# Running expert counts per tile across GpSimd and VectorE, with rank, gather, scatter and second-norm steps reordered

A Trainium2 kernel in raw Bass, reviewed for correctness before it was run.

## The reference

~~~python
import numpy as np
import jax
import jax.numpy as jnp
def _softmax(x, axis=-1):
    return jax.nn.softmax(x, axis=axis)
def _gelu(x):
    return jax.nn.gelu(x, approximate=True)
def _silu(x):
    return jax.nn.silu(x)
def _sigmoid(x):
    return jax.nn.sigmoid(x)
def _layernorm(x, axis=-1, eps=1e-05):
    m = jnp.mean(x, axis=axis, keepdims=True)
    v = jnp.var(x, axis=axis, keepdims=True)
    return (x - m) / jnp.sqrt(v + eps)
def _scatter_add(tgt, idx, src, axis=0):
    return tgt.at[idx].add(src)
def _segment_sum(src, seg, n):
    return jax.ops.segment_sum(src, seg, n)
kernel_name = 'mk_vit_tower_cls_d1_tok_img768_r4_b87bd7'
def setup_inputs(seed: int=0):
    np.random.seed(seed)
    _w = jnp.asarray
    def _rec_inputs():
        import jax
        import jax.numpy as jnp
        _rk = jax.random.key(seed)
        x = -0.000348323 + 0.999952 * jax.random.normal(jax.random.fold_in(_rk, 1), (16, 3, 96, 96), jnp.float32)
        cls_tok = 0.02 * jax.random.normal(jax.random.fold_in(_rk, 5), (1, 1, 192), jnp.float32)
        return (x, cls_tok)
    x, cls_tok = _rec_inputs()
    def _L0_tok_setup():
        import jax, jax.numpy as jnp
        import numpy as np
        PATCH = 16
        SHIFT = 1
        EPS = 1e-05
        def _shift_image(x, dy, dx):
            B, C, H, W = x.shape
            padded = jnp.pad(x, ((0, 0), (0, 0), (max(0, dy), max(0, -dy)), (max(0, dx), max(0, -dx))))
            return padded[:, :, max(0, -dy):max(0, -dy) + H, max(0, -dx):max(0, -dx) + W]
        key = jax.random.key(seed)
        k1, k2, k3 = jax.random.split(key, 3)
        B, C, H, Wd = (32, 3, 96, 96)
        dim = 192
        in_dim = 15 * PATCH * PATCH
        x = jax.random.normal(k1, (B, C, H, Wd), dtype=jnp.float32)
        W = jax.random.normal(k2, (in_dim, dim), dtype=jnp.float32) * (1.0 / np.sqrt(in_dim))
        b = jax.random.normal(k3, (dim,), dtype=jnp.float32) * 0.02
        gamma = jnp.ones((dim,), dtype=jnp.float32)
        beta = jnp.zeros((dim,), dtype=jnp.float32)
        return {'x': x, 'W': W, 'b': b, 'gamma': gamma, 'beta': beta}
    _L0_tok_all = _L0_tok_setup()
    _L0_tok_in = {k: v for k, v in _L0_tok_all.items() if k in ('W', 'b', 'gamma', 'beta')}
    del _L0_tok_all
    def _L0_attn_setup():
        import jax, jax.numpy as jnp
        import numpy as np
        B, N, C, H = (8, 256, 192, 12)
        D = C // H
        SCALE = D ** (-0.5)
        key = jax.random.key(seed)
        ks = jax.random.split(key, 5)
        s = lambda k, sh, fan: jax.random.normal(k, sh, jnp.float32) * fan ** (-0.5)
        return {'x': jax.random.normal(ks[0], (B, N, C), jnp.float32), 'w_qkv': s(ks[1], (C, 3 * C), C), 'b_qkv': jnp.zeros((3 * C,), jnp.float32), 'w_l': s(ks[2], (H, H), H), 'b_l': jnp.zeros((H,), jnp.float32), 'w_w': s(ks[3], (H, H), H), 'b_w': jnp.zeros((H,), jnp.float32), 'w_proj': s(ks[4], (C, C), C), 'b_proj': jnp.zeros((C,), jnp.float32)}
    _L0_attn_all = _L0_attn_setup()
    _L0_attn_in = {k: v for k, v in _L0_attn_all.items() if k in ('w_qkv', 'b_qkv', 'w_l', 'b_l', 'w_w', 'b_w', 'w_proj', 'b_proj')}
    del _L0_attn_all
    def _L0_ffn_setup():
        import jax, jax.numpy as jnp
        import numpy as np
        DECAY = 0.9
        EPS = 0.01
        TOP_K = 2
        key = jax.random.key(seed)
        k1, k2, k3, k4 = jax.random.split(key, 4)
        B, S, H, I, E = (4, 512, 192, 512, 8)
        return {'hidden_states': jax.random.normal(k1, (B, S, H), jnp.float32), 'router_w': jax.random.normal(k2, (E, H), jnp.float32) * 0.02, 'w1': jax.random.normal(k3, (E, I, H), jnp.float32) * 0.02, 'w2': jax.random.normal(k4, (E, H, I), jnp.float32) * 0.02}
    _L0_ffn_all = _L0_ffn_setup()
    _L0_ffn_in = {k: v for k, v in _L0_ffn_all.items() if k in ('router_w', 'w1', 'w2')}
    del _L0_ffn_all
    return {'x': x, 'cls_tok': cls_tok, 'L0_tok_W': _L0_tok_in['W'], 'L0_tok_b': _L0_tok_in['b'], 'L0_tok_gamma': _L0_tok_in['gamma'], 'L0_tok_beta': _L0_tok_in['beta'], 'L0_attn_w_qkv': _L0_attn_in['w_qkv'], 'L0_attn_b_qkv': _L0_attn_in['b_qkv'], 'L0_attn_w_l': _L0_attn_in['w_l'], 'L0_attn_b_l': _L0_attn_in['b_l'], 'L0_attn_w_w': _L0_attn_in['w_w'], 'L0_attn_b_w': _L0_attn_in['b_w'], 'L0_attn_w_proj': _L0_attn_in['w_proj'], 'L0_attn_b_proj': _L0_attn_in['b_proj'], 'L0_ffn_router_w': _L0_ffn_in['router_w'], 'L0_ffn_w1': _L0_ffn_in['w1'], 'L0_ffn_w2': _L0_ffn_in['w2']}
def reference(x, cls_tok, L0_tok_W, L0_tok_b, L0_tok_gamma, L0_tok_beta, L0_attn_w_qkv, L0_attn_b_qkv, L0_attn_w_l, L0_attn_b_l, L0_attn_w_w, L0_attn_b_w, L0_attn_w_proj, L0_attn_b_proj, L0_ffn_router_w, L0_ffn_w1, L0_ffn_w2):
    import jax
    import jax.numpy as jnp
    def _L0_tok_ref(x, W, b, gamma, beta):
        import jax, jax.numpy as jnp
        import numpy as np
        PATCH = 16
        SHIFT = 1
        EPS = 1e-05
        def _shift_image(x, dy, dx):
            B, C, H, W = x.shape
            padded = jnp.pad(x, ((0, 0), (0, 0), (max(0, dy), max(0, -dy)), (max(0, dx), max(0, -dx))))
            return padded[:, :, max(0, -dy):max(0, -dy) + H, max(0, -dx):max(0, -dx) + W]
        s = SHIFT
        x_cat = jnp.concatenate([x, _shift_image(x, -s, -s), _shift_image(x, -s, +s), _shift_image(x, +s, -s), _shift_image(x, +s, +s)], axis=1)
        B, C, H, Wd = x_cat.shape
        P = PATCH
        nh, nw = (H // P, Wd // P)
        patches = x_cat.reshape(B, C, nh, P, nw, P)
        patches = patches.transpose(0, 2, 4, 1, 3, 5)
        patches = patches.reshape(B, nh * nw, C * P * P)
        out = jnp.einsum('bnd,de->bne', patches, W) + b
        mu = jnp.mean(out, axis=-1, keepdims=True)
        var = jnp.mean(jnp.square(out - mu), axis=-1, keepdims=True)
        out = (out - mu) * jax.lax.rsqrt(var + EPS) * gamma + beta
        return out
    def _L0_attn_ref(x, w_qkv, b_qkv, w_l, b_l, w_w, b_w, w_proj, b_proj):
        import jax, jax.numpy as jnp
        import numpy as np
        B, N, C, H = (8, 256, 192, 12)
        D = C // H
        SCALE = D ** (-0.5)
        Bq, Nq, Cq = x.shape
        qkv = (x @ w_qkv + b_qkv).reshape(Bq, Nq, 3, H, D).transpose(2, 0, 3, 1, 4)
        q, k, v = (qkv[0] * SCALE, qkv[1], qkv[2])
        attn = jnp.einsum('bhnd,bhmd->bhnm', q, k)
        attn = jnp.einsum('bhnm,hg->bgnm', attn, w_l) + b_l[None, :, None, None]
        attn = jax.nn.softmax(attn, axis=-1)
        attn = jnp.einsum('bhnm,hg->bgnm', attn, w_w) + b_w[None, :, None, None]
        out = jnp.einsum('bhnm,bhmd->bnhd', attn, v).reshape(Bq, Nq, Cq)
        return out @ w_proj + b_proj
    def _L0_ffn_ref(hidden_states, router_w, w1, w2):
        import jax, jax.numpy as jnp
        import numpy as np
        DECAY = 0.9
        EPS = 0.01
        TOP_K = 2
        B, S, H = hidden_states.shape
        E = router_w.shape[0]
        flat = hidden_states.reshape(B * S, H)
        logits = flat @ router_w.T
        probs = jax.nn.softmax(logits, axis=-1)
        topk_probs, topk_idx = jax.lax.top_k(probs, TOP_K)
        importance = jax.lax.stop_gradient(probs).sum(axis=0)
        running = jnp.ones((E,), dtype=flat.dtype)
        blended = running + (1.0 - DECAY) * (importance - running)
        running = blended + EPS
        balance = running[topk_idx]
        balanced = topk_probs / balance
        balanced = balanced / balanced.sum(axis=-1, keepdims=True)
        h = jnp.einsum('th,eih->tei', flat, w1)
        h = jax.nn.silu(h)
        outs = jnp.einsum('tei,ehi->teh', h, w2)
        sel = jnp.take_along_axis(outs, topk_idx[:, :, None], axis=1)
        combined = (sel * balanced[..., None]).sum(axis=1)
        return combined.reshape(B, S, H)
    h = _L0_tok_ref(x, L0_tok_W, L0_tok_b, L0_tok_gamma, L0_tok_beta)
    h = jnp.concatenate([jnp.broadcast_to(cls_tok, (h.shape[0], 1, h.shape[2])), h], axis=1)
    h = h + _L0_attn_ref(_layernorm(h, axis=-1), L0_attn_w_qkv, L0_attn_b_qkv, L0_attn_w_l, L0_attn_b_l, L0_attn_w_w, L0_attn_b_w, L0_attn_w_proj, L0_attn_b_proj)
    h = h + _L0_ffn_ref(_layernorm(h, axis=-1), L0_ffn_router_w, L0_ffn_w1, L0_ffn_w2)
    return h
_drawn_inputs = setup_inputs
def setup_inputs(seed=0):
    import zlib
    import numpy as np
    out = dict(_drawn_inputs(seed))
    spreads = {'L0_tok_gamma': (1.0, 0.2),
     'L0_tok_beta': (0.0, 0.1),
     'L0_attn_b_qkv': (0.0, 0.1),
     'L0_attn_b_l': (0.0, 0.1),
     'L0_attn_b_w': (0.0, 0.1),
     'L0_attn_b_proj': (0.0, 0.1)}
    factors = {}
    for name, (base, spread) in spreads.items():
        noise = np.random.default_rng([zlib.crc32(name.encode()), seed]).standard_normal(out[name].shape)
        drawn = base * np.exp(spread * noise) if base else spread * noise
        out[name] = jnp.asarray(drawn.astype(out[name].dtype))
    for name, factor in factors.items():
        out[name] = (out[name] * factor).astype(out[name].dtype)
    return out
~~~

## The kernel before

This version passed the check below.

Parts that the change does not touch are left out, as marked.

~~~python
from contextlib import ExitStack
import concourse.bass as bass
from concourse import mybir
F32 = mybir.dt.float32
U32 = mybir.dt.uint32
I32 = mybir.dt.int32
ALU = mybir.AluOpType
ACT = mybir.ActivationFunctionType
AX = mybir.AxisListType
P = 128
IMAGES = 16
SIDE = 96
PATCH = 16
GRID = SIDE // PATCH
TOK = GRID * GRID + 1
T = IMAGES * TOK
TILES = -(-T // P)
TP = TILES * P
TAIL = T - (TILES - 1) * P
C = 192
HC = C // 2
HEADS = 12
DH = C // HEADS
SCALE = DH ** -0.5
EXPERTS = 8
INNER = 512
IC = INNER // P
TOPK = 2
FIXED = EXPERTS
SLOTS = (TOPK * T - EXPERTS) // P + EXPERTS
LOOSE = SLOTS - FIXED
LATE = 3
SENT = SLOTS - LATE
GATHERED = 2
REGION = TILES * P
SPARE = EXPERTS * REGION
NOID = 4 * TILES * P
NOROW = SPARE + 2 * P
FILL = 7
FAR = 1 << 13
WIN = PATCH + 2
KIN = 3 * WIN * WIN
KC = -(-(KIN + 1) // P)
SHIFTS = 5
LEAD = 2
CHUNK_ORDER = tuple(range(KC))
# ... lines 47 to 55 left out
OFFSETS = ((1, 1), (2, 2), (2, 0), (0, 2), (0, 0))
PLACES = window_places()
PLANES = tuple(max(len(p[3]) for p in PLACES[P * k:P * k + P]) for k in range(KC))
CHUNK_W = tuple(n * C + LEAD * P for n in PLANES)
CHUNK_AT = tuple(sum(CHUNK_W[:k]) for k in range(KC + 1))
PAIRS = IMAGES // 2
GM = HEADS * TOK
GQ = HEADS // 3
CHK = 3 * TOK
EPS = 1e-5
STEP = 0.1
QH = 310
CW = C + 1
CR = C + EXPERTS
RING = 4
VWS = 3
PART = 2
EMB_BANKS = (0, 1, 2, 3, 3)
TILE_AFTER = {((P * (i + 1) - 1) // TOK if i < TILES - 1 else IMAGES - 1) // 2: i for i in range(TILES)}
def build(nc, patches, pixels, gamma, base, ident, w_in, mix_l, bias_l, mix_w, bias_w,
          w_out, w_out_t, router, consts, tokens, w1, w2, out):
    with ExitStack() as ctx:
        def sb(name, shape, dt=F32):
            return ctx.enter_context(nc.sbuf_tensor(name, shape, dt))
        def sem(name):
            return ctx.enter_context(nc.semaphore(name))
        ps = ctx.enter_context(nc.psum_tensor("ps", [P, 8, 512], F32))
# ... lines 83 to 96 left out
        xrows = nc.dram_tensor("xrows", (NOROW, CW), F32, kind="Internal").ap()
        vrows = nc.dram_tensor("vrows", (T, C), F32, kind="Internal").ap()
        shares = nc.dram_tensor("shares", (TOPK * TP, 1), F32, kind="Internal").ap()
        yrows = nc.dram_tensor("yrows", (TOPK * TP, C), F32, kind="Internal").ap()
# ... lines 101 to 159 left out
        vw = sb("vw", [P, VWS, 2, GQ, C])
        lg = sb("lg", [P, TILES, EXPERTS])
        pr = sb("pr", [P, TILES, EXPERTS])
        top = sb("top", [P, TILES, 8])
        tid = sb("tid", [P, TILES, 8], U32)
        r1 = sb("r1", [P, TILES])
        r2 = sb("r2", [P, TILES])
        oh = sb("oh", [P, 2, TILES, EXPERTS])
        om = sb("om", [P, TILES, EXPERTS])
        before = sb("before", [P, 3, EXPERTS])
        over = sb("over", [P, EXPERTS, TILES - 1])
        need = sb("need", [P, EXPERTS])
        b8 = sb("b8", [P, EXPERTS, EXPERTS])
        ends = sb("ends", [P, EXPERTS])
        s4 = sb("s4", [P, 2, TILES, EXPERTS])
        sl = sb("sl", [P, 2, TILES])
        sidx = sb("sidx", [P, 2, TILES], U32)
        ej = sb("ej", [1, LOOSE, EXPERTS])
        en = sb("en", [1, LOOSE])
# ... lines 179 to 297 left out
        def _(sp):
# ... lines 299 to 322 left out
            for i in range(TILES):
                n = P if i < TILES - 1 else TAIL
                sp.wait_ge(vn_ready, i + 1)
                sp.dma_start(vrows[P * i:P * i + n, :], vn[0:n, i, 0:C]).then_inc(v_sent, 16)
                sp.wait_ge(v_sent, 16 * (i + 1))
                a, z = WHOLE[i], WHOLE[i + 1]
                keys = vrows[a * TOK:z * TOK, :].rearrange("(b m) n -> m b n", m=TOK)
                for r in range(3):
                    for lo, hi in ((0, 32), (32, TOK)):
                        sp.dma_start(v3[TOK * r + lo:TOK * r + hi, a:z, :], keys[lo:hi]).then_inc(v_back[i], 16)
                if i == 1:
                    sp.wait_ge(zero_set, 2)
                    sp.dma_start(xrows.rearrange("(p a s) n -> p a (s n)", p=P, s=FILL),
                                 zero[:, :, :].rearrange("p s n -> p (s n)").unsqueeze(1).to_broadcast([P, NOROW // (P * FILL), FILL * CW])).then_inc(cleared, 16)
                if i == 2:
                    sp.dma_start(yrows.rearrange("(s p) n -> p s n", p=P),
                                 zero[:, 0, 0:C].unsqueeze(1).to_broadcast([P, TOPK * TILES, C])).then_inc(cleared, 16)
            sp.wait_ge(tok_done, TILES)
            sp.dma_start(numbers, tokens).then_inc(ld_no, 16)
            def weights_in(t):
                if t >= RING:
                    sp.wait_ge(hid_ps, t - RING + 1)
                if t < FIXED:
                    wide, narrow = w1[:, t, :, :], w2[:, t, :, :]
                else:
                    expert = nc.sync.value_load(et[0:1, t - FIXED:t - FIXED + 1], min_val=0, max_val=EXPERTS - 1)
                    wide = w1[:, bass.ds(expert, 1), :, :].rearrange("p a c n -> p (a c) n")
# ... lines 350 to 360 left out
            for t in range(RING):
                weights_in(t)
            sp.wait_ge(scattered, 16 * TOPK * TILES)
            for t in range(GATHERED, RING):
                rows_in(t)
# ... lines 366 to 375 left out
            for i in range(TILES):
                n = P if i < TILES - 1 else TAIL
                sp.dma_start(yg[0:n, i, :, :], yrows.rearrange("(k p i) n -> i p k n", k=TOPK, p=P)[i, 0:n]).then_inc(back[i], 16)
            for i in range(0, TILES, 2):
                n = P if i < TILES - 1 else TAIL
# ... lines 381 to 384 left out
        def _(pool):
            nc.gpsimd.memset(ones[:, :], 1.0).then_inc(ones_set, 1)
            pool.wait_ge(ones_set, 1)
            nc.gpsimd.memset(wqkv[HC:P, :, :], 0.0).then_inc(in_pad_set, 1)
# ... lines 389 to 394 left out
            def root(n, var, to, eps_sem, signal, count):
                nc.gpsimd.tensor_scalar(ve[:, n:n + 1], var, EPS, None, ALU.add).then_inc(eps_sem, 1)
                pool.wait_ge(eps_sem, count)
                nc.gpsimd.tensor_tensor(to, ve[:, n:n + 1], half[:, :], ALU.pow).then_inc(signal, 1)
# ... lines 399 to 412 left out
            def values_here(j):
                pool.wait_ge(v_back[min(i for i in range(TILES) if WHOLE[i + 1] >= 2 * j + 2)], 96)
                if j >= VWS:
                    pool.wait_ge(pv_done, j - VWS + 1)
# ... lines 417 to 421 left out
            def root2(i):
                pool.wait_ge(spread2_ready, i + 1)
                root(2 * TILES + i, mv[:, i, 1:2], r2s[:, i:i + 1], eps2_in, rs2_ready, i + 1)
            def scatter(i, choices=range(TOPK)):
                n = P if i < TILES - 1 else TAIL
                pool.wait_ge(idx_ready, i + 1)
                for k in choices:
                    pool.wait_ge(row_made if k else x2_ready, i + 1)
                    nc.gpsimd.indirect_dma_start(
                        out=xrows, out_offset=bass.IndirectOffsetOnAxis(ap=sidx[0:n, k, i:i + 1], axis=0),
                        in_=xid[0:n, i, k, :], in_offset=None, bounds_check=SPARE - 1, oob_is_err=False).then_inc(scattered, 16)
            pool.wait_ge(ld_wm, 48)
            values_here(0)
# ... lines 435 to 446 left out
            values_mixed(3, 0)
            def share_out(i):
                pool.wait_ge(oh_set, i + 1)
                nc.gpsimd.tensor_tensor(om[:, i, :], oh[:, 0, i, :], oh[:, 1, i, :], ALU.add).then_inc(m_ready, 1)
                pool.wait_ge(m_ready, i + 1)
                nc.gpsimd.tensor_tensor(before[:, i + 1, :], before[:, i, :] if i else region, om[:, i, :], ALU.add).then_inc(before_set, 1)
            second_norm(TILES - 1)
            pool.wait_ge(ld_rt, 64)
            nc.gpsimd.tensor_copy(xid[:, :, :, C:CW], ids).then_inc(id_set, 1)
            values_mixed(3, 1)
            root2(0)
            values_here(4)
            values_mixed(4, 0)
            values_mixed(4, 1)
            share_out(0)
            values_here(5)
            values_mixed(5, 0)
            values_mixed(5, 1)
            values_here(6)
            values_mixed(6, 0)
            values_mixed(6, 1)
            root2(1)
            share_out(1)
            values_here(7)
            values_mixed(7, 0)
            values_mixed(7, 1)
            pool.wait_ge(cleared, 32)
            pool.wait_ge(id_set, 1)
            scatter(0)
            root2(2)
            scatter(1)
            root2(3)
            scatter(2, (0,))
            root2(4)
            scatter(2, (1,))
            scatter(3)
            scatter(4)
            def slot_ids(t):
                pool.wait_ge(ld_g[t], 16)
                nc.gpsimd.tensor_copy(sid[:, t:t + 1], xg[:, t, C:CW]).then_inc(sid_ready, 1)
            def row_shares(t):
# ... lines 488 to 490 left out
                nc.gpsimd.indirect_dma_start(
                    out=row_share[:, t - SENT:t - SENT + 1], out_offset=None, in_=shares,
                    in_offset=bass.IndirectOffsetOnAxis(ap=sid[:, t:t + 1], axis=0),
                    bounds_check=TOPK * TP - 1, oob_is_err=False).then_inc(share_in[t - SENT], 16)
            slot_ids(0)
            slot_ids(1)
            for t in range(SENT):
# ... lines 498 to 500 left out
                nc.gpsimd.indirect_dma_start(
                    out=yrows, out_offset=bass.IndirectOffsetOnAxis(ap=sid[:, t:t + 1], axis=0),
                    in_=yo[:, t % 4, :], in_offset=None, bounds_check=TOPK * TP - 1, oob_is_err=False).then_inc(y_out[t % 4], 16)
                if t >= SENT - 2:
                    row_shares(t + 2)
# ... lines 506 to 510 left out
        def _(act):
# ... lines 512 to 520 left out
            act.wait_ge(score_pads_set, 1)
            nc.scalar.activation(qk[HC:HC + 1, 0, :], ones[HC:HC + 1, 0:1].to_broadcast([1, TP]), ACT.Copy).then_inc(score_pads_set, 1)
            clear(early[HC:P, CHUNK_AT[-1]:], score_pads_set)
            clear(pt[HC:P, :, :, :], mix_pads_set)
# ... lines 525 to 535 left out
            def values_out(i):
                act.wait_ge(vn_ps, i + 1)
                nc.scalar.activation(vn[:, i, :], ps[:, 7, 0:CR], ACT.Copy).then_inc(vn_ready, 1)
            def queries_keys_out(i):
                act.wait_ge(qk_ps, i + 1)
                nc.scalar.activation(qk[0:HC, :, P * i:P * i + P], ps[0:HC, 6, :].rearrange("p (n t) -> p n t", n=4),
                                     ACT.Copy).then_inc(qk_ready, 1)
            def scale_keys(c, g, a, z):
                nc.scalar.activation(
                    ks[0:HC, c, a:z, g * TOK:(g + 1) * TOK], qk[0:HC, 2 + c, a * TOK:z * TOK].rearrange("p (b m) -> p b m", m=TOK),
                    ACT.Copy, scale=wls[:, c, g:g + 1]).then_inc(ks_act, 1)
            def normal(i):
                act.wait_ge(spread2_ready, i + 1)
                nc.scalar.activation(nm[:, i:i + 1], mv[:, i, 0:1], ACT.Copy, scale=-1.0).then_inc(nm_ready, 1)
# ... lines 550 to 552 left out
                act.wait_ge(nb_ready, i + 1)
                nc.scalar.activation(xid[:, i, 0, 0:C], h[:, i, :], ACT.Identity, bias=nb[:, i:i + 1], scale=r2s[:, i:i + 1]).then_inc(x2_ready, 1)
                nc.scalar.activation(xid[:, i, 1, 0:C], h[:, i, :], ACT.Identity, bias=nb[:, i:i + 1], scale=r2s[:, i:i + 1]).then_inc(row_made, 1)
            def expo(j):
                act.wait_ge(sub_done, j + 1)
# ... lines 558 to 593 left out
            scale_some(9, HEADS, 0, *GROUP_B)
            natural(0)
            for j in range(1, PAIRS):
                turned(j)
                if j == 2:
                    normal_t(4)
                if j == 3:
                    act.wait_ge(qk_ready, TILES)
                    scale_some(0, 8, 1, *GROUP_C)
                    normal(0)
                if j == 4:
                    scale_some(0, 8, 0, *PAIR_7)
                if j == 5:
                    clear(w1r[HC:P, RING - 1, :, :], wide_pads_set)
                if j + 2 < PAIRS:
                    expo(j + 2)
                if j == 4:
                    scale_some(8, HEADS, 0, *PAIR_7)
                if j == 6:
                    normal(1)
                if j == 1:
                    values_out(3)
                    queries_keys_out(3)
                natural(j)
                if j == 2:
                    values_out(4)
                    queries_keys_out(4)
                if j == 3:
                    scale_some(8, HEADS, 1, *GROUP_C)
            normal(2)
            normal(3)
            normal(4)
            act.wait_ge(lg_ready, 1)
            nc.scalar.activation(pr[:, :, :], lg[:, :, :], ACT.Exp).then_inc(ex_ready, 1)
            act.wait_ge(gather_ps, 1)
            nc.scalar.activation(xgt[0:HC, 0:GATHERED, 1, :], ps[0:HC, 1, 0:GATHERED * P].rearrange("p (s t) -> p s t", s=GATHERED),
                                 ACT.Copy).then_inc(taken_ready, 1)
            act.wait_ge(half_set, 1)
            nc.scalar.activation(warm[:, :], half[:, :], ACT.Silu)
            for s in range(SLOTS + 1):
                if s == GATHERED + 1:
                    act.wait_ge(wk_ready, 1)
                    nc.scalar.dma_start(shares.rearrange("(k p i) o -> p k (i o)", k=TOPK, p=P), wk[:, :, :]).then_inc(wk_out, 16)
                if s < SLOTS:
                    act.wait_ge(hid_ps, s + 1)
# ... lines 639 to 654 left out
        def _(dve):
# ... lines 656 to 663 left out
            for k in CHUNK_ORDER:
                dve.wait_ge(ld_c[k], 16)
                n = PLANES[k]
                while n > 2:
                    m = n // 2
                    link(nc.vector.tensor_tensor(chunk[k][:, 0:m * C], chunk[k][:, 0:m * C], chunk[k][:, (n - m) * C:n * C], ALU.add))
                    n -= m
                nc.vector.tensor_tensor(wsum[:, k, :], chunk[k][:, 0:C], chunk[k][:, C:2 * C], ALU.add).then_inc(w_summed, 1)
            def first(i):
                dve.wait_ge(tok_done, i + 1)
# ... lines 674 to 689 left out
            def keys(j, c):
                dve.wait_ge(qk_ready, (74 * j + 73) // P + 1)
                nc.vector.tensor_tensor(
                    ks[0:HC, c, 2 * j:2 * j + 2, :].rearrange("p a (g m) -> p a g m", g=HEADS),
                    qk[0:HC, 2 + c, 2 * j * TOK:2 * (j + 1) * TOK].rearrange("p (a m) -> p a m", a=2).unsqueeze(2).to_broadcast([HC, 2, HEADS, TOK]),
                    wls[:, c, :].unsqueeze(1).unsqueeze(3).to_broadcast([HC, 2, HEADS, TOK]), ALU.mult).then_inc(ks_pair, 1)
            def value_sums(n):
                a, z = VSUM[n]
                dve.wait_ge(xnt_ready, (z * TOK - 1) // P + 1)
# ... lines 699 to 719 left out
            nc.vector.scalar_tensor_tensor(out=wqkv[0:HC, :, 3 * C:], in0=ps[0:HC, 7, 0:EXPERTS].unsqueeze(1).to_broadcast([HC, 2, EXPERTS]),
                                           scalar=-1.0 / C, in1=rw[:, :, :], op0=ALU.mult, op1=ALU.add).then_inc(rw_ready, 1)
            second(2)
            third(2)
# ... lines 724 to 736 left out
            def soft_b(j):
# ... lines 738 to 742 left out
                link(nc.vector.reciprocal(shares, sm[:, b, :]))
                nc.vector.tensor_tensor(pb, pb, shares.unsqueeze(2).to_broadcast([P, HEADS, TOK]), ALU.mult).then_inc(p_done, 1)
            def router_seen():
                dve.wait_ge(vs_ps, 1)
                dve.wait_ge(out_pad_set, 1)
                nc.vector.tensor_copy(wo[:, :, C:], ps[:, 3, WO_AT:WO_AT + 2 * EXPERTS].rearrange("p (c e) -> p c e", c=2)).then_inc(wo_ready, 1)
            def heads_out(j):
                dve.wait_ge(ot_ps, j + 1)
                dve.wait_ge(vb_ready, 2 if 2 * j + 2 <= VSUM[0][1] else 4)
                nc.vector.tensor_tensor(
                    ot[0:HC, :, 2 * j * TOK:2 * (j + 1) * TOK].rearrange("p c (a t) -> p c a t", a=2),
                    ps[0:HC, 6, 0:2 * P].rearrange("p (c a t) -> p c a t", c=2, a=2)[:, :, :, 0:TOK],
                    vb[:, :, 2 * j:2 * j + 2].unsqueeze(3).to_broadcast([HC, 2, 2, TOK]), ALU.add).then_inc(ot_done, 1)
            def norm2a(i):
                dve.wait_ge(pj_done, i + 1)
                nc.vector.tensor_tensor(h[:, i, :], h[:, i, :], ps[:, OUT_BANKS[i], 0:C], ALU.add).then_inc(h1_ready, 1)
                dve.wait_ge(h1_ready, i + 1)
                link(nc.vector.bn_stats(st[:, i, :], h[:, i, :]))
                nc.vector.bn_aggr(mv[:, i, :], st[:, i, :]).then_inc(spread2_ready, 1)
            def score(i):
                dve.wait_ge(pj_done, i + 1)
                dve.wait_ge(vn_ready, i + 1)
                nc.vector.scalar_tensor_tensor(out=raw[:, i, :], in0=ps[:, OUT_BANKS[i], C:CR], scalar=rs[:, i:i + 1], in1=vn[:, i, C:CR],
                                               op0=ALU.mult, op1=ALU.add).then_inc(raw_read, 1)
            def choose(i):
                dve.wait_ge(raw_read, i + 1)
                link(nc.vector.max(top[:, i, :], raw[:, i, :]))
                nc.vector.max_index(tid[:, i, :], top[:, i, :], raw[:, i, :]).then_inc(tid_ready, 1)
                dve.wait_ge(tid_ready, i + 1)
                nc.vector.tensor_tensor(oh[:, :, i, :], iot.unsqueeze(1).to_broadcast([P, TOPK, EXPERTS]),
                                        tid[:, i, 0:TOPK].unsqueeze(2).to_broadcast([P, TOPK, EXPERTS]), ALU.is_equal).then_inc(oh_set, 1)
            def place(i):
                dve.wait_ge(rank_ps, i + 1)
                nc.vector.tensor_tensor(
                    s4[:, :, i, :], oh[:, :, i, :],
                    ps[:, RANK_BANKS[i], RANK_AT[i]:RANK_AT[i] + EXPERTS].unsqueeze(1).to_broadcast([P, TOPK, EXPERTS]), ALU.mult).then_inc(rank_read, 1)
            def take(i):
                if i == 0:
                    dve.wait_ge(ld_no, 16)
                    dve.wait_ge(wo_ready, 1)
                dve.wait_ge(rank_ps, i + 1)
                nc.vector.tensor_tensor(
                    taking[:, i, :, :], place_nos,
                    ps[:, RANK_BANKS[i], RANK_AT[i]:RANK_AT[i] + GATHERED].unsqueeze(2).to_broadcast([P, GATHERED, P]),
                    ALU.is_equal).then_inc(taking_set, 1)
            def row_numbers(i):
                dve.wait_ge(rank_read, i + 1)
                link(nc.vector.reduce_sum(sl[:, :, i], s4[:, :, i, :], AX.X))
                nc.vector.tensor_copy(sidx[:, :, i], sl[:, :, i]).then_inc(idx_ready, 1)
# ... lines 792 to 803 left out
            dve.wait_ge(pads_set, 3)
            value_sums(0)
            soft_b(2)
            soft_a(3)
# ... lines 808 to 814 left out
            third(4)
            heads_out(1)
            keys(5, 0)
            soft_a(4)
            norm2a(0)
            score(0)
            soft_b(4)
            keys(5, 1)
            choose(0)
            soft_a(5)
            heads_out(2)
            keys(6, 0)
            soft_b(5)
            heads_out(3)
            soft_a(6)
            norm2a(1)
            score(1)
            place(0)
            row_numbers(0)
            soft_b(6)
            value_sums(1)
            heads_out(4)
            choose(1)
            soft_a(7)
            value_bias(1)
            take(0)
            soft_b(7)
            heads_out(5)
            place(1)
            row_numbers(1)
            take(1)
            norm2a(2)
            heads_out(6)
            score(2)
            choose(2)
            norm2a(3)
            score(3)
            choose(3)
            place(2)
            heads_out(7)
            take(2)
            row_numbers(2)
            norm2a(4)
            score(4)
            choose(4)
            place(3)
            take(3)
            place(4)
            take(4)
            row_numbers(3)
            row_numbers(4)
            nc.vector.tensor_tensor(om[:, 2:, :], oh[:, 0, 2:, :], oh[:, 1, 2:, :], ALU.add)
            nc.vector.tensor_tensor(lg[:, :, :], raw[:, :, :], top[:, :, 0:1].to_broadcast([P, TILES, EXPERTS]), ALU.subtract)
            link(nc.vector.reciprocal(spread[:, :], rs[:, :]))
            dve.wait_ge(rs2_ready, TILES)
            link(nc.vector.tensor_tensor(spread[:, :], spread[:, :], r2s[:, :], ALU.mult))
            nc.vector.tensor_tensor(lg[:, :, :], lg[:, :, :], spread[:, :].unsqueeze(2).to_broadcast([P, TILES, EXPERTS]),
                                    ALU.mult).then_inc(lg_ready, 1)
            dve.wait_ge(gather_ps, 1)
            nc.vector.tensor_copy(xgt[0:HC, 0:GATHERED, 0, :], ps[0:HC, 0, 0:GATHERED * P].rearrange("p (s t) -> p s t", s=GATHERED)).then_inc(taken_ready, 1)
            dve.wait_ge(ex_ready, 1)
            link(nc.vector.reduce_sum(r1[:, :], pr[:, :, :], AX.X))
            link(nc.vector.reciprocal(r2[:, :], r1[:, :]))
            nc.vector.tensor_tensor(pr[:, :, :], pr[:, :, :], r2[:, :].unsqueeze(2).to_broadcast([P, TILES, EXPERTS]),
                                    ALU.mult).then_inc(pr_ready, 1)
            dve.wait_ge(counts_ps, 1)
            link(nc.vector.tensor_tensor(over[:, :, :], ps[:, 6, 0:EXPERTS].unsqueeze(2).to_broadcast([P, EXPERTS, TILES - 1]),
                                         steps, ALU.is_gt))
# ... lines 883 to 888 left out
            link(nc.vector.tensor_tensor(ejt[:, :, :], ej[:, :, :], need[0:1, :].unsqueeze(1).to_broadcast([1, LOOSE, EXPERTS]), ALU.mult))
            nc.vector.tensor_scalar(et[:, :], en[:, :], float(EXPERTS - 1), 0.0, ALU.min, ALU.max).then_inc(et_ready, 1)
            link(nc.vector.reduce_sum(ahead[:, :], ejt[:, :, :], AX.X))
            link(nc.vector.scalar_tensor_tensor(out=used_row[:, :], in0=ahead[:, :], scalar=-float(P), in1=first_row[0:1, :],
                                                op0=ALU.mult, op1=ALU.add))
            link(nc.vector.scalar_tensor_tensor(out=used_row[:, :], in0=en[:, :], scalar=float(REGION), in1=used_row[:, :],
                                                op0=ALU.mult, op1=ALU.add))
            nc.vector.tensor_scalar(rown[:, :], used_row[:, :], float(SPARE), 0.0, ALU.min, ALU.max).then_inc(rows_ready, 1)
            def weights():
                dve.wait_ge(pr_ready, 1)
# ... lines 899 to 915 left out
            def late_share(i):
                rows = P if i < TILES - 1 else TAIL
                dve.wait_ge(late_ps, i + 1)
                dve.wait_ge(routed, ROUTED.index((i, 1)) + 1)
                nc.vector.tensor_tensor(h[0:rows, i, :], h[0:rows, i, :], ps[0:rows, LATE_BANKS[i], 0:C], ALU.add).then_inc(late_done, 1)
            def routed_share(i, k):
                n = ROUTED.index((i, k))
# ... lines 923 to 929 left out
                nc.vector.scalar_tensor_tensor(out=h[0:rows, i, :], in0=yg[0:rows, i, k, :], scalar=wk[0:rows, k, i:i + 1],
                                               in1=h[0:rows, i, :], op0=ALU.mult, op1=ALU.add).then_inc(routed, 1)
            weights()
            for s in range(GATHERED, SLOTS):
                dve.wait_ge(xg_ps, s - GATHERED + 1)
                nc.vector.tensor_copy(xgt[0:HC, s % 3, :, :], ps[0:HC, TURN_BANKS[s % 2], 0:2 * P].rearrange("p (c t) -> p c t", c=2)).then_inc(xgt_ready, 1)
                if SENT - 1 <= s < SLOTS - 1:
# ... lines 937 to 942 left out
        def _(pe):
# ... lines 944 to 979 left out
            def queries_keys(i):
# ... lines 981 to 983 left out
                if i >= 3:
                    pe.wait_ge(ot_done, i - 2)
                for n in range(4):
                    for c in range(2):
# ... lines 988 to 990 left out
            def scores(j):
                if j >= 2:
                    pe.wait_ge(p_done, j - 1)
                for c in range(2):
                    if (j, c) in KEYS_ACT:
# ... lines 996 to 1003 left out
            def turn(j):
                pe.wait_ge(p_done, j + 1)
                if j >= 2:
                    pe.wait_ge(pt_done, j - 1)
                if j in (1, 3):
                    pe.wait_ge(xnt_ready, TILES - 1 if j == 1 else TILES)
                for c in range(GQ):
                    m = nc.tensor.transpose(ps[0:CHK, 4 + j % 2, P * c:P * c + P], prob[:, j % 2, CHK * c:CHK * c + CHK], idn[:, :])
# ... lines 1012 to 1023 left out
            def turn_out(j):
                pe.wait_ge(oh_ready, j + 1)
                if j >= 1:
                    pe.wait_ge(ot_done, j)
                if j <= 2:
                    pe.wait_ge(qk_ready, j + 3)
# ... lines 1030 to 1032 left out
            def value_totals(n):
# ... lines 1034 to 1045 left out
                for o in range(2):
                    for c in range(2):
                        kk = HC + 1 - c
                        m = nc.tensor.matmul(ps[0:HC, 3, VS_AT + o * IMAGES + a:VS_AT + o * IMAGES + z], wqkv[0:kk, c, 2 * C + HC * o:2 * C + HC * o + HC],
                                             xsum[0:kk, c, a:z], start=(c == 0), stop=(c == 1))
                m.then_inc(vs_ps, 1)
            def project(i):
                pe.wait_ge(ot_done, {v: k for k, v in TILE_AFTER.items()}[i] + 1)
                pe.wait_ge(vb_ready, 2 if i <= 1 else 4)
                if i == 0:
                    pe.wait_ge(wo_ready, 1)
                elif i < TILES - 1:
                    pe.wait_ge(h1_ready, i)
                    pe.wait_ge(raw_read, i)
                for c in range(2):
                    m = nc.tensor.matmul(ps[:, OUT_BANKS[i], 0:CR], ot[:, c, P * i:P * i + P], wo[:, c, :], start=(c == 0), stop=(c == 1))
                m.then_inc(pj_done, 1)
            def rank(i):
                b, o = RANK_BANKS[i], RANK_AT[i]
                n = P if i < TILES - 1 else TAIL
                pe.wait_ge(oh_set, i + 1)
                if i == 0:
                    pe.wait_ge(vn_ready, TILES)
                elif i == 1:
                    pe.wait_ge(rank_read, 1)
                    pe.wait_ge(taking_set, 1)
                elif i == 2:
                    pe.wait_ge(rank_read, 2)
                    pe.wait_ge(taking_set, 2)
                elif i == 3:
                    pe.wait_ge(ot_done, PAIRS)
                if i < 3:
                    if i >= 1:
                        pe.wait_ge(before_set, i)
                    nc.tensor.matmul(ps[:, b, o:o + EXPERTS], ones[:, :], before[:, i, :] if i else region, start=True, stop=False)
                elif i == 3:
                    nc.tensor.matmul(ps[:, b, o:o + EXPERTS], ones[:, :], before[:, 2, :], start=True, stop=False)
                    for k in range(TOPK):
                        nc.tensor.matmul(ps[:, b, o:o + EXPERTS], ones[:, :], oh[:, k, 2, :], start=False, stop=False)
                for k in range(TOPK):
                    m = nc.tensor.matmul(ps[:, b, o:o + EXPERTS], earlier_token[0:n, :], oh[0:n, k, i, :], start=False, stop=(k == TOPK - 1))
                m.then_inc(rank_ps, 1)
            def ranks_so_far():
                pe.wait_ge(rank_read, 3)
                pe.wait_ge(taking_set, 3)
                b, o = RANK_BANKS[4], RANK_AT[4]
                nc.tensor.matmul(ps[:, b, o:o + EXPERTS], ones[:, :], before[:, 2, :], start=True, stop=False)
                for i in (2, 3):
                    for k in range(TOPK):
                        nc.tensor.matmul(ps[:, b, o:o + EXPERTS], ones[:, :], oh[:, k, i, :], start=False, stop=False)
            def counts():
                pe.wait_ge(rank_read, 4)
                pe.wait_ge(taking_set, 4)
                nc.tensor.matmul(ps[:, 6, 0:EXPERTS], ones[:, :], before[:, 2, :], start=True, stop=False)
                for i in range(2, TILES):
                    n = P if i < TILES - 1 else TAIL
                    for k in range(TOPK):
                        m = nc.tensor.matmul(ps[:, 6, 0:EXPERTS], ones[0:n, :], oh[0:n, k, i, :], start=False, stop=(i == TILES - 1 and k == TOPK - 1))
                m.then_inc(counts_ps, 1)
            pe.wait_ge(ld_rw, 16)
            pe.wait_ge(ones_set, 1)
            for c in range(2):
                m = nc.tensor.matmul(ps[:, 7, 0:EXPERTS], ones[0:HC, :], rw[:, c, :], start=(c == 0), stop=(c == 1))
            m.then_inc(rw_ps, 1)
            embed(2)
            pe.wait_ge(ld_idn, 16)
            turn_normal(0)
            embed(3, CHUNK_ORDER[:2])
# ... lines 1114 to 1155 left out
            turn(4)
            rank(0)
            turn_out(3)
            scores(6)
# ... lines 1160 to 1164 left out
            value_totals(1)
            weigh(5)
            turn(6)
            turn_out(5)
            rank(1)
            weigh(6)
            project(2)
            turn(7)
            turn_out(6)
            project(3)
            weigh(7)
            def gather(i):
                n = P if i < TILES - 1 else TAIL
                if i == 0:
                    pe.wait_ge(p_done, PAIRS)
                pe.wait_ge(x2_ready, i + 1)
                pe.wait_ge(taking_set, i + 1)
                for c in range(2):
                    m = nc.tensor.matmul(ps[0:HC, c, 0:GATHERED * P], xid[0:n, i, 0, HC * c:HC * c + HC],
                                         taking[0:n, i, :, :].rearrange("p s t -> p (s t)"), start=(i == 0), stop=(i == TILES - 1))
                if i == TILES - 1:
                    m.then_inc(gather_ps, 1)
            def importance():
                pe.wait_ge(pr_ready, 1)
                for i in range(TILES):
                    n = P if i < TILES - 1 else TAIL
                    m = nc.tensor.matmul(ps[:, 7, 0:EXPERTS], ones[0:n, :], pr[0:n, i, :], start=(i == 0), stop=(i == TILES - 1))
                m.then_inc(imp_ps, 1)
            rank(2)
            turn_out(7)
            project(4)
            gather(0)
            gather(1)
            rank(3)
            ranks_so_far()
            gather(2)
            rank(4)
            gather(3)
            gather(4)
            counts()
            def turn_in(s):
                pe.wait_ge(ld_g[s], 16)
                if s > GATHERED + 1:
                    pe.wait_ge(xgt_ready, s - GATHERED - 1)
                else:
                    pe.wait_ge(rows_ready, 1)
                for c in range(2):
                    m = nc.tensor.transpose(ps[0:HC, TURN_BANKS[s % 2], P * c:P * c + P], xg[:, s, HC * c:HC * c + HC], idn[:, :])
                m.then_inc(xg_ps, 1)
            def widen(s):
                if s < GATHERED:
                    pe.wait_ge(taken_ready, 2)
                else:
                    pe.wait_ge(xgt_ready, s - GATHERED + 1)
                pe.wait_ge(ld_w1[s % RING], 16 * (s // RING + 1))
                if s >= 2:
# ... lines 1221 to 1226 left out
            def narrow(s):
# ... lines 1228 to 1231 left out
                else:
                    pe.wait_ge(pt_done, PAIRS)
                for q in range(IC):
                    m = nc.tensor.matmul(ps[:, 4 + s % 2, 0:C], ht[:, s % 2, q, :], w2r[:, s % RING, q, :],
                                         start=(q == 0), stop=(q == IC - 1))
                m.then_inc(y_ps, 1)
            def late(s):
# ... lines 1239 to 1241 left out
                if l == 0:
                    pe.wait_ge(idx_ready, TILES)
                    pe.wait_ge(xgt_ready, SLOTS - GATHERED)
                    pe.wait_ge(hid_ready, SLOTS - 1)
                for i in range(TILES):
# ... lines 1247 to 1259 left out
            widen(2)
            for s in range(GATHERED, SLOTS):
                if s + 1 < SLOTS:
                    widen(s + 1)
# ... lines 1264 to 1267 left out
                narrow(s)
            for s in range(SENT + 1, SLOTS):
                late(s)
CONSTS = [P, EXPERTS * (TILES - 1), EXPERTS * EXPERTS, LOOSE, LOOSE, EXPERTS, EXPERTS, TILES * TOPK]
CONSTS = tuple(sum(CONSTS[:i + 1]) for i in range(len(CONSTS)))
ROUTED = ((0, 0), (1, 0), (0, 1), (1, 1), (2, 0), (3, 0), (2, 1), (3, 1), (4, 0), (4, 1))
LATE_BANKS = (2, 3, 6, 7, 1)
OUT_BANKS = (3, 3, 3, 3, 2)
TURN_BANKS = (6, 3)
RANK_BANKS = (7, 7, 7, 6, 7)
VSUM = ((0, 10), (10, IMAGES))
VS_AT = 2 * C
WO_AT = VS_AT + 2 * IMAGES
RANK_AT = (C + EXPERTS, C + EXPERTS, C + EXPERTS, 0, C + EXPERTS)
SPREADS = [(0, 0), (0, 1), (1, 0), (1, 1), (0, 2), (1, 2), (0, 3), (1, 3), (0, 4), (1, 4)]
WHOLE = [0] + [P * (i + 1) // TOK for i in range(TILES - 1)] + [IMAGES]
PAIR_2, GROUP_B, GROUP_C, PAIR_7 = (4, 6), (6, 10), (12, IMAGES), (14, IMAGES)
KEYS_DVE = ((0, 0), (0, 1), (1, 0), (1, 1), (2, 0), (3, 1), (4, 1), (5, 0), (5, 1), (6, 0))
KEYS_ACT = {(2, 1): HEADS, (3, 0): 2 * HEADS, (4, 0): 2 * HEADS, (6, 1): 3 * HEADS, (7, 1): 3 * HEADS, (7, 0): 4 * HEADS}
def kernel(x, cls_tok, L0_tok_W, L0_tok_b, L0_tok_gamma, L0_tok_beta, L0_attn_w_qkv, L0_attn_b_qkv, L0_attn_w_l, L0_attn_b_l,
           L0_attn_w_w, L0_attn_b_w, L0_attn_w_proj, L0_attn_b_proj, L0_ffn_router_w, L0_ffn_w1, L0_ffn_w2):
    import numpy as np
    import concourse.bacc as bacc
# ... lines 1291 to 1333 left out
    arrays = {
# ... lines 1335 to 1338 left out
        "bias_l": np.tile(np.repeat(f(L0_attn_b_l), TOK), IMAGES)[None],
# ... lines 1340 to 1351 left out
    for name, a in arrays.items():
        sent[f"in_{name}"] = np.ascontiguousarray(a)
        args.append(nc.dram_tensor(f"in_{name}", a.shape, F32, kind="ExternalInput").ap())
    args.append(nc.dram_tensor("out", (T, C), F32, kind="ExternalOutput").ap())
# ... lines 1356 to 1359 left out
~~~

## The change

The running count of tokens per expert is extended to every tile: GpSimd produces the first two prefixes and VectorE the rest through `counted(i)`. Each `rank(i)` then needs one prefix matmul plus the in-tile terms, and `ranks_so_far` and the long `counts` chain disappear. The rank of tile 3 moves to spare columns of bank 3, so it no longer waits for the last heads. The first gather, the second-norm activations, the scatters and the DRAM clears are reordered so that the routing tail starts earlier.

~~~diff
--- before.py
+++ after.py
@@ -165,9 +165,9 @@
         r1 = sb("r1", [P, TILES])
         r2 = sb("r2", [P, TILES])
         oh = sb("oh", [P, 2, TILES, EXPERTS])
         om = sb("om", [P, TILES, EXPERTS])
-        before = sb("before", [P, 3, EXPERTS])
+        before = sb("before", [P, TILES, EXPERTS])
         over = sb("over", [P, EXPERTS, TILES - 1])
         need = sb("need", [P, EXPERTS])
         b8 = sb("b8", [P, EXPERTS, EXPERTS])
         ends = sb("ends", [P, EXPERTS])
@@ -329,13 +329,13 @@
                 keys = vrows[a * TOK:z * TOK, :].rearrange("(b m) n -> m b n", m=TOK)
                 for r in range(3):
                     for lo, hi in ((0, 32), (32, TOK)):
                         sp.dma_start(v3[TOK * r + lo:TOK * r + hi, a:z, :], keys[lo:hi]).then_inc(v_back[i], 16)
-                if i == 1:
+                if i == 2:
                     sp.wait_ge(zero_set, 2)
                     sp.dma_start(xrows.rearrange("(p a s) n -> p a (s n)", p=P, s=FILL),
                                  zero[:, :, :].rearrange("p s n -> p (s n)").unsqueeze(1).to_broadcast([P, NOROW // (P * FILL), FILL * CW])).then_inc(cleared, 16)
-                if i == 2:
+                if i == 3:
                     sp.dma_start(yrows.rearrange("(s p) n -> p s n", p=P),
                                  zero[:, 0, 0:C].unsqueeze(1).to_broadcast([P, TOPK * TILES, C])).then_inc(cleared, 16)
             sp.wait_ge(tok_done, TILES)
             sp.dma_start(numbers, tokens).then_inc(ld_no, 16)
@@ -465,17 +465,18 @@
             values_here(6)
             values_mixed(6, 0)
             values_mixed(6, 1)
             root2(1)
-            share_out(1)
             values_here(7)
             values_mixed(7, 0)
             values_mixed(7, 1)
+            share_out(1)
             pool.wait_ge(cleared, 32)
             pool.wait_ge(id_set, 1)
             scatter(0)
+            scatter(1, (0,))
             root2(2)
-            scatter(1)
+            scatter(1, (1,))
             root2(3)
             scatter(2, (0,))
             root2(4)
             scatter(2, (1,))
@@ -599,19 +600,19 @@
                     normal_t(4)
                 if j == 3:
                     act.wait_ge(qk_ready, TILES)
                     scale_some(0, 8, 1, *GROUP_C)
-                    normal(0)
                 if j == 4:
                     scale_some(0, 8, 0, *PAIR_7)
                 if j == 5:
                     clear(w1r[HC:P, RING - 1, :, :], wide_pads_set)
+                    normal(0)
                 if j + 2 < PAIRS:
                     expo(j + 2)
                 if j == 4:
                     scale_some(8, HEADS, 0, *PAIR_7)
-                if j == 6:
-                    normal(1)
+                if j >= 6:
+                    normal(j - 5)
                 if j == 1:
                     values_out(3)
                     queries_keys_out(3)
                 natural(j)
@@ -619,9 +620,8 @@
                     values_out(4)
                     queries_keys_out(4)
                 if j == 3:
                     scale_some(8, HEADS, 1, *GROUP_C)
-            normal(2)
             normal(3)
             normal(4)
             act.wait_ge(lg_ready, 1)
             nc.scalar.activation(pr[:, :, :], lg[:, :, :], ACT.Exp).then_inc(ex_ready, 1)
@@ -770,8 +770,15 @@
                 nc.vector.max_index(tid[:, i, :], top[:, i, :], raw[:, i, :]).then_inc(tid_ready, 1)
                 dve.wait_ge(tid_ready, i + 1)
                 nc.vector.tensor_tensor(oh[:, :, i, :], iot.unsqueeze(1).to_broadcast([P, TOPK, EXPERTS]),
                                         tid[:, i, 0:TOPK].unsqueeze(2).to_broadcast([P, TOPK, EXPERTS]), ALU.is_equal).then_inc(oh_set, 1)
+            def counted(i):
+                dve.wait_ge(oh_set, i + 1)
+                nc.vector.tensor_tensor(om[:, i, :], oh[:, 0, i, :], oh[:, 1, i, :], ALU.add).then_inc(m_ready, 1)
+                if i < TILES - 1:
+                    dve.wait_ge(m_ready, i + 1)
+                    dve.wait_ge(before_set, i)
+                    nc.vector.tensor_tensor(before[:, i + 1, :], before[:, i, :], om[:, i, :], ALU.add).then_inc(before_set, 1)
             def place(i):
                 dve.wait_ge(rank_ps, i + 1)
                 nc.vector.tensor_tensor(
                     s4[:, :, i, :], oh[:, :, i, :],
@@ -820,8 +827,9 @@
             score(0)
             soft_b(4)
             keys(5, 1)
             choose(0)
+            value_sums(1)
             soft_a(5)
             heads_out(2)
             keys(6, 0)
             soft_b(5)
@@ -831,9 +839,8 @@
             score(1)
             place(0)
             row_numbers(0)
             soft_b(6)
-            value_sums(1)
             heads_out(4)
             choose(1)
             soft_a(7)
             value_bias(1)
@@ -846,25 +853,27 @@
             norm2a(2)
             heads_out(6)
             score(2)
             choose(2)
+            counted(2)
             norm2a(3)
             score(3)
             choose(3)
+            counted(3)
             place(2)
             heads_out(7)
             take(2)
             row_numbers(2)
+            place(3)
+            take(3)
             norm2a(4)
             score(4)
             choose(4)
-            place(3)
-            take(3)
+            row_numbers(3)
+            counted(4)
             place(4)
             take(4)
-            row_numbers(3)
             row_numbers(4)
-            nc.vector.tensor_tensor(om[:, 2:, :], oh[:, 0, 2:, :], oh[:, 1, 2:, :], ALU.add)
             nc.vector.tensor_tensor(lg[:, :, :], raw[:, :, :], top[:, :, 0:1].to_broadcast([P, TILES, EXPERTS]), ALU.subtract)
             link(nc.vector.reciprocal(spread[:, :], rs[:, :]))
             dve.wait_ge(rs2_ready, TILES)
             link(nc.vector.tensor_tensor(spread[:, :], spread[:, :], r2s[:, :], ALU.mult))
@@ -1065,44 +1074,32 @@
                 n = P if i < TILES - 1 else TAIL
                 pe.wait_ge(oh_set, i + 1)
                 if i == 0:
                     pe.wait_ge(vn_ready, TILES)
-                elif i == 1:
-                    pe.wait_ge(rank_read, 1)
-                    pe.wait_ge(taking_set, 1)
-                elif i == 2:
-                    pe.wait_ge(rank_read, 2)
-                    pe.wait_ge(taking_set, 2)
-                elif i == 3:
-                    pe.wait_ge(ot_done, PAIRS)
-                if i < 3:
-                    if i >= 1:
-                        pe.wait_ge(before_set, i)
-                    nc.tensor.matmul(ps[:, b, o:o + EXPERTS], ones[:, :], before[:, i, :] if i else region, start=True, stop=False)
-                elif i == 3:
-                    nc.tensor.matmul(ps[:, b, o:o + EXPERTS], ones[:, :], before[:, 2, :], start=True, stop=False)
-                    for k in range(TOPK):
-                        nc.tensor.matmul(ps[:, b, o:o + EXPERTS], ones[:, :], oh[:, k, 2, :], start=False, stop=False)
+                else:
+                    pe.wait_ge(before_set, i)
+                    if i != 3:
+                        pe.wait_ge(rank_read, min(i, 3))
+                        pe.wait_ge(taking_set, min(i, 3))
+                nc.tensor.matmul(ps[:, b, o:o + EXPERTS], ones[:, :], before[:, i, :] if i else region, start=True, stop=False)
                 for k in range(TOPK):
                     m = nc.tensor.matmul(ps[:, b, o:o + EXPERTS], earlier_token[0:n, :], oh[0:n, k, i, :], start=False, stop=(k == TOPK - 1))
                 m.then_inc(rank_ps, 1)
-            def ranks_so_far():
-                pe.wait_ge(rank_read, 3)
-                pe.wait_ge(taking_set, 3)
-                b, o = RANK_BANKS[4], RANK_AT[4]
-                nc.tensor.matmul(ps[:, b, o:o + EXPERTS], ones[:, :], before[:, 2, :], start=True, stop=False)
-                for i in (2, 3):
-                    for k in range(TOPK):
-                        nc.tensor.matmul(ps[:, b, o:o + EXPERTS], ones[:, :], oh[:, k, i, :], start=False, stop=False)
             def counts():
-                pe.wait_ge(rank_read, 4)
-                pe.wait_ge(taking_set, 4)
-                nc.tensor.matmul(ps[:, 6, 0:EXPERTS], ones[:, :], before[:, 2, :], start=True, stop=False)
-                for i in range(2, TILES):
-                    n = P if i < TILES - 1 else TAIL
-                    for k in range(TOPK):
-                        m = nc.tensor.matmul(ps[:, 6, 0:EXPERTS], ones[0:n, :], oh[0:n, k, i, :], start=False, stop=(i == TILES - 1 and k == TOPK - 1))
-                m.then_inc(counts_ps, 1)
+                pe.wait_ge(m_ready, TILES)
+                nc.tensor.matmul(ps[:, 6, 0:EXPERTS], ones[:, :], before[:, 4, :], start=True, stop=False)
+                nc.tensor.matmul(ps[:, 6, 0:EXPERTS], ones[0:TAIL, :], om[0:TAIL, 4, :], start=False, stop=True).then_inc(counts_ps, 1)
+            def gather(i):
+                n = P if i < TILES - 1 else TAIL
+                if i == 0:
+                    pe.wait_ge(p_done, PAIRS)
+                pe.wait_ge(x2_ready, i + 1)
+                pe.wait_ge(taking_set, i + 1)
+                for c in range(2):
+                    m = nc.tensor.matmul(ps[0:HC, c, 0:GATHERED * P], xid[0:n, i, 0, HC * c:HC * c + HC],
+                                         taking[0:n, i, :, :].rearrange("p s t -> p (s t)"), start=(i == 0), stop=(i == TILES - 1))
+                if i == TILES - 1:
+                    m.then_inc(gather_ps, 1)
             pe.wait_ge(ld_rw, 16)
             pe.wait_ge(ones_set, 1)
             for c in range(2):
                 m = nc.tensor.matmul(ps[:, 7, 0:EXPERTS], ones[0:HC, :], rw[:, c, :], start=(c == 0), stop=(c == 1))
@@ -1170,34 +1167,22 @@
             weigh(6)
             project(2)
             turn(7)
             turn_out(6)
+            gather(0)
             project(3)
             weigh(7)
-            def gather(i):
-                n = P if i < TILES - 1 else TAIL
-                if i == 0:
-                    pe.wait_ge(p_done, PAIRS)
-                pe.wait_ge(x2_ready, i + 1)
-                pe.wait_ge(taking_set, i + 1)
-                for c in range(2):
-                    m = nc.tensor.matmul(ps[0:HC, c, 0:GATHERED * P], xid[0:n, i, 0, HC * c:HC * c + HC],
-                                         taking[0:n, i, :, :].rearrange("p s t -> p (s t)"), start=(i == 0), stop=(i == TILES - 1))
-                if i == TILES - 1:
-                    m.then_inc(gather_ps, 1)
             def importance():
                 pe.wait_ge(pr_ready, 1)
                 for i in range(TILES):
                     n = P if i < TILES - 1 else TAIL
                     m = nc.tensor.matmul(ps[:, 7, 0:EXPERTS], ones[0:n, :], pr[0:n, i, :], start=(i == 0), stop=(i == TILES - 1))
                 m.then_inc(imp_ps, 1)
             rank(2)
             turn_out(7)
+            rank(3)
             project(4)
-            gather(0)
             gather(1)
-            rank(3)
-            ranks_so_far()
             gather(2)
             rank(4)
             gather(3)
             gather(4)
@@ -1273,13 +1258,13 @@
 ROUTED = ((0, 0), (1, 0), (0, 1), (1, 1), (2, 0), (3, 0), (2, 1), (3, 1), (4, 0), (4, 1))
 LATE_BANKS = (2, 3, 6, 7, 1)
 OUT_BANKS = (3, 3, 3, 3, 2)
 TURN_BANKS = (6, 3)
-RANK_BANKS = (7, 7, 7, 6, 7)
+RANK_BANKS = (7, 7, 7, 3, 7)
 VSUM = ((0, 10), (10, IMAGES))
 VS_AT = 2 * C
 WO_AT = VS_AT + 2 * IMAGES
-RANK_AT = (C + EXPERTS, C + EXPERTS, C + EXPERTS, 0, C + EXPERTS)
+RANK_AT = (CR,) * TILES
 SPREADS = [(0, 0), (0, 1), (1, 0), (1, 1), (0, 2), (1, 2), (0, 3), (1, 3), (0, 4), (1, 4)]
 WHOLE = [0] + [P * (i + 1) // TOK for i in range(TILES - 1)] + [IMAGES]
 PAIR_2, GROUP_B, GROUP_C, PAIR_7 = (4, 6), (6, 10), (12, IMAGES), (14, IMAGES)
 KEYS_DVE = ((0, 0), (0, 1), (1, 0), (1, 1), (2, 0), (3, 1), (4, 1), (5, 0), (5, 1), (6, 0))
~~~

## The check

The check is the build for the chip, then a run in the instruction-level simulator with its race detector on. The run must end, and the outputs must be finite and agree with the reference within bounds. The ways it can end:

A. it passes
B. a data race: two accesses to the same memory (SBUF, PSUM or DRAM) that nothing orders, a PSUM bank conflict among them
C. a semaphore race: a wait that different increments can meet, or an increment or clear that is not ordered with a wait and can change what the wait sees
D. deadlock or hang: instructions wait on each other for ever, whether the build finds the cycle, the simulator stops, or the run times out
E. NaN or inf turns up in an output or on the way
F. wrong values: finite, but they differ from the reference by more than the check allows
G. a read of memory that was never written or still holds another tile's data, or an access out of bounds
H. the build refuses the kernel: no space, an operand or instruction that the hardware rules do not allow, or a check of the builder such as low-precision accumulation
I. the chip stops the program with an error

## The review, before the run

**Least trusted place: `m_ready`.** Before the change only GpSimd raised it. Now `share_out(0)` and `share_out(1)` raise it on GpSimd, and `counted(2..4)` raise it on VectorE.

`share_out(1)` issues `om[:, 1, :]`, then `pool.wait_ge(m_ready, i + 1)`, a wait for 2. That wait is meant to confirm GpSimd's own second add. `counted(2)` waits only on `dve.wait_ge(oh_set, i + 1)` before its own `.then_inc(m_ready, 1)`. Its `dve.wait_ge(before_set, i)` comes after that increment.

The question is whether anything earlier on VectorE implies that `share_out(1)` has finished:
- `place(1)` needs `rank(1)`, which needs `before_set` 1. That covers only `share_out(0)`.
- `norm2a(2)` and `score(2)` need `project(2)`, which needs `heads_out(5)`.
- `heads_out(6)` needs `turn_out(6)`, hence ScalarE's sixth `natural`, hence `normal(1)`, hence `root2(1)`. On GpSimd `root2(1)` comes before `values_mixed(7, ·)` and `share_out(1)`.
- The consumers of `before_set` 2 and of `values_mixed(7, 1)` are `rank(2)` and `weigh(7)`. Neither is needed before `counted(2)`.

So no path exists. The value 2 can be reached by adds 0 and 1 or by adds 0 and 2. In the second case GpSimd may read `om[:, 1, :]` before its own add has landed. Moving `share_out(1)` behind pair 7's value mixing widens the window. Placing the `before_set` wait ahead of the `om` add, or using a separate semaphore, would close it.

**`before_set`: safe.** VectorE waits for 2 before raising it to 3, and then raises it to 4. The `rank` waits 1 to 4 each have one possible set of increments. The later `m_ready` waits (3, 4, 5) need every earlier increment, so they are also unambiguous.

**Bank 3, columns 200:208, `rank(3)`: safe.** It waits for `oh_set` 4, which follows `choose(3)` and so `score(3)` and `norm2a(3)`, the readers of `project(3)`. Its `start=True` clears no open group. `project(4)` uses bank 2. The next writer of bank 3 is `turn_in(3)`, behind `rows_ready`, which VectorE raises after `place(3)` and `take(3)`.

**Bank 7: safe.** `rank(4)` waits for `rank_read` 3 and `taking_set` 3, so tile 2's readers are finished.

**Bank 6, `counts`: safe.** `m_ready` 5 comes after `heads_out(7)` on VectorE, and `project(4)` has already waited for `ot_done` 8.

**Banks 0 and 1, early `gather(0)`: safe as far as shown.** `p_done` 8 frees the score banks. The visible matmuls before `gather(1)` use banks 2, 3, 6 and 7. The body of `weigh` is omitted, but its bank appears to be 2.

**Deadlock: none found.** `normal(2)` now precedes ScalarE's last `natural`. It needs `root2(2)`, behind `scatter(0)` and `scatter(1, (0,))`, which need `row_numbers(1)`, `normal(1)` and `cleared` 32. None needs the last `natural`. `weigh(7)` itself waits for `turned(7)`, the mixed values and `oh_ready` 7, which `natural(6)` raises. `place(3)` needs `rank(3)`, which needs `choose(3)` and `counted(2)`, already issued. `gather(3)` and `gather(4)` need `root2(3)` and `root2(4)`, and the scatters ahead of them need earlier rows only.

**Values and shapes: safe.** `before` has slots 1 to 4 written before reading, and slot 0 is replaced by `region`. The prefix for tile 4 equals the old sum. `counts` adds `om[0:TAIL, 4, :]` with TAIL = 80, so padding rows stay out.

**DRAM clears: safe.** Both still precede the scatters through `cleared` 32.

Chances: A 0.15, B 0.06, C 0.70, D 0.04, E 0.01, F 0.02, G 0.01, H 0.01, I 0.00.

Forecast: C

## The result

The version failed with a semaphore race.

~~~text
SemaphoreRace: DVE (I-1430) increments semaphore 197:m_ready from 2 to 3 and is not ordered after Pool (I-609)'s wait for it >= 2, which can be met by Pool (I-607) (incremented it to 2) and also by this update: on hardware the wait may pass after either.
~~~

## The repair

A later version passed the same check. Against the failing version:

~~~diff
--- before.py
+++ after.py
@@ -767,18 +767,19 @@
             def choose(i):
                 dve.wait_ge(raw_read, i + 1)
                 link(nc.vector.max(top[:, i, :], raw[:, i, :]))
                 nc.vector.max_index(tid[:, i, :], top[:, i, :], raw[:, i, :]).then_inc(tid_ready, 1)
                 dve.wait_ge(tid_ready, i + 1)
                 nc.vector.tensor_tensor(oh[:, :, i, :], iot.unsqueeze(1).to_broadcast([P, TOPK, EXPERTS]),
                                         tid[:, i, 0:TOPK].unsqueeze(2).to_broadcast([P, TOPK, EXPERTS]), ALU.is_equal).then_inc(oh_set, 1)
             def counted(i):
                 dve.wait_ge(oh_set, i + 1)
+                dve.wait_ge(m_ready, i)
                 nc.vector.tensor_tensor(om[:, i, :], oh[:, 0, i, :], oh[:, 1, i, :], ALU.add).then_inc(m_ready, 1)
                 if i < TILES - 1:
                     dve.wait_ge(m_ready, i + 1)
                     dve.wait_ge(before_set, i)
                     nc.vector.tensor_tensor(before[:, i + 1, :], before[:, i, :], om[:, i, :], ALU.add).then_inc(before_set, 1)
             def place(i):
                 dve.wait_ge(rank_ps, i + 1)
                 nc.vector.tensor_tensor(
                     s4[:, :, i, :], oh[:, :, i, :],
~~~

## Why

The fault is that two engines count on one semaphore and the second engine does not wait for the first. Before the change only GpSimd raised `m_ready`, among the lines shown. It did so in `share_out`, once for tile 0 and once for tile 1. VectorE's old add over `om[:, 2:, :]` raised nothing.

The change adds `counted(i)` on VectorE:

`dve.wait_ge(oh_set, i + 1)`
`nc.vector.tensor_tensor(om[:, i, :], oh[:, 0, i, :], oh[:, 1, i, :], ALU.add).then_inc(m_ready, 1)`

`oh_set` is raised by VectorE's own `choose(i)`, so this wait says nothing about GpSimd. The wait on `before_set` that would look at GpSimd stands below the increment.

The intended count is 1 and 2 from `share_out(0)` and `share_out(1)`, then 3, 4 and 5 from `counted(2)`, `counted(3)` and `counted(4)`. GpSimd's `pool.wait_ge(m_ready, i + 1)` in `share_out(1)` is a wait for 2, meant to say that the add into `om[:, 1, :]` is done.

The message fits this count. The Pool increment to 2 (I-607) is that add, the Pool wait for 2 (I-609) is the one that follows it, and the DVE increment from 2 to 3 (I-1430) is the add in `counted(2)`.

A bad order would be as follows. `share_out(0)` brings `m_ready` to 1. VectorE runs through `choose(2)` and its add in `counted(2)` brings it to 2. GpSimd's wait for 2 can then pass on tile 2's increment while its own add for tile 1 is unfinished. The next instruction forms `before[:, 2, :]` from `om[:, 1, :]`.

The shown lines contain no edge that forbids it. `place(1)` on VectorE needs `rank(1)`, which waits for `before_set` 1, and that proves only `share_out(0)`. On TensorE, `rank(2)`, which waits for `before_set` 2, comes after `project(2)` and `turn_out(6)`, the steps that VectorE needs before `counted(2)`. The checker's finding of no order agrees.

The wait for 1 in `share_out(0)` is not affected, because that same path through `rank(1)` orders it before `counted(2)`.

The repair adds one line before the add: `dve.wait_ge(m_ready, i)`. For `counted(2)` it waits for 2. VectorE has not raised the semaphore yet, so only the two GpSimd adds can bring it there. VectorE's first increment then always starts from 2, and GpSimd's wait for 2 can no longer be met without its own add.

The increment is still not placed after GpSimd's wait. That does not matter, since the value already stands at 2 when VectorE adds to it. The line therefore cures the ambiguity and does not merely silence the check.

For `counted(3)` and `counted(4)` the new wait changes nothing. The waits for 3 and 4 inside `counted(2)` and `counted(3)` have already passed on the same engine.

The rest of the change stays in the repaired version: the new bank for `rank(3)`, the early `gather(0)`, the reordered scatters, norms and clears. None of it causes this message. Moving `share_out(1)` behind `values_mixed(7, 1)` may give the bad order more time, but at its old place it also stood after `root2(1)`, with no edge to `counted(2)` in the lines shown.

Moving the `before_set` wait above the add should also order the two engines (not run). In the message the increments come in the intended order, Pool to 2 and then DVE from 2 to 3; it reports the order that hardware may take, and does not show that any value was wrong.

## On a chip

The ambiguity is real on a chip by the code: the wait for 2 can pass on VectorE's increment and so lose its meaning. Whether a wrong value would follow is not settled, because the GPSIMD page describes stale reads when a different Q7 core wrote the partitions, while here both adds are elementwise over the same partitions, so each core reads what it wrote itself. If the stale read did occur, `before[:, 2, :]` and the row places derived from it would be wrong.

## The review in hindsight

The review was right in letter and cause. The deciding step was to list who raises `m_ready` on each engine and then to see that in `counted(2)` the `before_set` wait "comes after that increment". It then searched for an indirect order through `place(1)`, `project(2)` and `turn_out(6)`, and found that none reached `share_out(1)`. It also cleared the waits for 3, 4 and 5 correctly, since each needs every earlier increment.

Two details are loose. "ScalarE's sixth `natural`" is a miscount: the call for pair 6 is the seventh, because `natural(0)` comes first. The statement that GpSimd may read `om[:, 1, :]` too early was made without asking whether the same Q7 core writes and reads those partitions. Neither touches the forecast.

The remedy it named first, the `before_set` wait ahead of the add, differs from the repair that passed and was not run.

## What to carry to other kernels

When a counter that one engine raised gains a second engine that raises it, look at every wait on the lower values and ask whether the new increments could meet it early. Check that the second engine's first increment is ordered after all of the first engine's increments that those waits count, by a wait of its own or through other engines; a wait placed after the increment is too late. A wait on the second engine's own semaphore, as with `oh_set` here, gives no order between the two engines.
